# A change to a kernel

A Trainium2 kernel in Tile for eight cores. Each change is traced through the code before it is run; then its result is given, and at the end why.

## The inputs

From the reference program:

~~~python
kernel_name = 'mk_adj_preln_d1_adj_r2_1a02b4'
_drawn_inputs = setup_float32
def setup_float32(seed: int=0):
    np.random.seed(seed)
    _w = jnp.asarray
    def _rec_inputs():
        import jax
        import jax.numpy as jnp
        _gk = jax.random.key(0)
        x = -0.0002928 + 1 * jax.random.normal(jax.random.fold_in(_gk, 1), (16, 512, 256), jnp.float32)
        _a = jax.random.bernoulli(jax.random.fold_in(_gk, 2), 0.03125, (512, 512))
        _a = jnp.logical_or(_a, jnp.swapaxes(_a, -1, -2))
        _a = jnp.logical_or(_a, jnp.eye(512, dtype=bool))
        _af = _a.astype(jnp.float32)
        adj = _af
        return (x, adj)
    x, adj = _rec_inputs()
    def _L0_gnn_setup():
        import jax, jax.numpy as jnp
        import numpy as np
        B, N, D, H = (4, 1024, 256, 8)
        HD = D // H
        key = jax.random.key(0)
        ks = jax.random.split(key, 10)
        x = jax.random.normal(ks[0], (B, N, D), dtype=jnp.float32)
        adj = (jax.random.uniform(ks[1], (N, N)) < 0.1).astype(jnp.float32)
        s = 1.0 / np.sqrt(D)
        Wq = jax.random.normal(ks[2], (D, D), dtype=jnp.float32) * s
        Wk = jax.random.normal(ks[3], (D, D), dtype=jnp.float32) * s
        Wv = jax.random.normal(ks[4], (D, D), dtype=jnp.float32) * s
        Wo = jax.random.normal(ks[5], (D, D), dtype=jnp.float32) * s
        bq = jnp.zeros((D,), jnp.float32)
        bk = jnp.zeros((D,), jnp.float32)
        bv = jnp.zeros((D,), jnp.float32)
        bo = jnp.zeros((D,), jnp.float32)
        return {'x': x, 'adj': adj, 'Wq': Wq, 'bq': bq, 'Wk': Wk, 'bk': bk, 'Wv': Wv, 'bv': bv, 'Wo': Wo, 'bo': bo}
    _L0_gnn_all = _L0_gnn_setup()
    _L0_gnn_in = {k: v for k, v in _L0_gnn_all.items() if k in ('Wq', 'bq', 'Wk', 'bk', 'Wv', 'bv', 'Wo', 'bo')}
    del _L0_gnn_all
    return {'x': x, 'adj': adj, 'L0_gnn_Wq': _L0_gnn_in['Wq'], 'L0_gnn_bq': _L0_gnn_in['bq'], 'L0_gnn_Wk': _L0_gnn_in['Wk'], 'L0_gnn_bk': _L0_gnn_in['bk'], 'L0_gnn_Wv': _L0_gnn_in['Wv'], 'L0_gnn_bv': _L0_gnn_in['bv'], 'L0_gnn_Wo': _L0_gnn_in['Wo'], 'L0_gnn_bo': _L0_gnn_in['bo']}
def setup_float32(seed=0):
    import zlib
    import numpy as np
    out = dict(_drawn_inputs(seed))
    spreads = {'L0_gnn_bq': (0.0, 0.8),
     'L0_gnn_bk': (0.0, 0.8),
     'L0_gnn_bv': (0.0, 0.1),
     'L0_gnn_bo': (0.0, 0.1)}
    factors = {}
    for name, (base, spread) in spreads.items():
        noise = np.random.default_rng([zlib.crc32(name.encode()), seed]).standard_normal(out[name].shape)
        drawn = base * np.exp(spread * noise) if base else spread * noise
        out[name] = jnp.asarray(drawn.astype(out[name].dtype))
    for name, factor in factors.items():
        out[name] = (out[name] * factor).astype(out[name].dtype)
    return out
def setup_inputs():
    return {k: jnp.asarray(v).astype(jnp.bfloat16) for k, v in setup_float32(0).items()}
~~~

## The kernel

This version passes the check below.

~~~python
import math
import concourse.bass as bass
import concourse.tile as tile
from concourse import masks, mybir
from concourse.libnrt import (
    PhysicalAddress,
    get_dma_mask_from_physical,
    logical_to_physical_core_id,
)
BF16 = mybir.dt.bfloat16
F32 = mybir.dt.float32
ACT = mybir.ActivationFunctionType
ALU = mybir.AluOpType
ENG = mybir.EngineType
NB, N, D, H, HD = 2, 512, 256, 8, 32
QC = 2
QN = N // QC
SCALE = 1.0 / math.sqrt(HD)
EPS = 1e-5
def input_shard_spec():
    return {"x": (("core_a", "core_b", "hbm"), None, None)}
def bcast(ap, axis, n):
    shape = list(ap.shape)
    return ap.unsqueeze(axis).broadcast_to([*shape[:axis], n, *shape[axis:]])
def root_of(arm):
    phys = logical_to_physical_core_id(arm.logical - arm.logical % 8, arm.node_id_4)
    return phys, PhysicalAddress.from_phys(phys, node_id=arm.node_id_4)
def kernel(tc: tile.TileContext, ins: dict, outs: list) -> None:
    nc = tc.nc
    x, adj = ins["x"], ins["adj"]
    out = outs[0]
    with (
        tc.sbuf_pool(name="const", bufs=1) as cp,
        tc.sbuf_pool(name="work", bufs=1) as wp,
        tc.psum_pool(name="ps", bufs=3) as ps,
        tc.psum_pool(name="acc", bufs=1) as pacc,
    ):
        xs = cp.tile([128, NB, 4, D], BF16, name="xs")
        w = {}
        for k in ("q", "k", "v", "o"):
            w[k] = cp.tile([128, 2, D], BF16, name="w" + k)
        brow = cp.tile([6, 128], BF16, name="brow")
        bob = cp.tile([128, D], BF16, name="bob")
        adjs = cp.tile([128, 4, N], BF16, name="adjs")
        nc.sync.dma_start(out=xs[:, 0], in_=x[0].rearrange("(p t) f -> p t f", t=4))
        nc.scalar.dma_start(out=w["q"][:], in_=ins["L0_gnn_Wq"][:, :].rearrange("(c p) e -> p c e", p=128))
        nc.scalar.dma_start(out=w["k"][:], in_=ins["L0_gnn_Wk"][:, :].rearrange("(c p) e -> p c e", p=128))
        for i, k in enumerate(("q", "k", "v")):
            nc.sync.dma_start(out=brow[2 * i : 2 * i + 2, :], in_=ins["L0_gnn_b" + k][:].rearrange("(c p) -> c p", p=128))
        nc.sync.dma_start(out=w["v"][:], in_=ins["L0_gnn_Wv"][:, :].rearrange("(c p) e -> p c e", p=128))
        nc.sync.dma_start(out=adjs[:], in_=adj[:, :].rearrange("(p t) k -> p t k", t=4))
        nc.sync.dma_start(out=xs[:, 1], in_=x[1].rearrange("(p t) f -> p t f", t=4))
        nc.sync.dma_start(out=w["o"][:], in_=ins["L0_gnn_Wo"][:, :].rearrange("(c p) e -> p c e", p=128))
        nc.sync.dma_start(out=bob[:], in_=ins["L0_gnn_bo"][:].unsqueeze(0).broadcast_to([128, D]))
        ident = cp.tile([128, 128], BF16, name="ident")
        masks.make_identity(nc, ident[:])
        ones = cp.tile([128, 32], BF16, name="ones")
        nc.vector.memset(ones[:], 1.0)
        epst = cp.tile([128, 1], F32, name="epst")
        nc.vector.memset(epst[:], EPS)
        pb = ps.tile([128, 6], BF16, tag="s", name="pb")
        nc.tensor.transpose(pb[:], brow[:], ident[:6, :6])
        bcol = cp.tile([128, 6], F32, name="bcol")
        nc.vector.tensor_copy(bcol[:], pb[:])
        bvc = cp.tile([128, 2], BF16, name="bvc")
        nc.vector.tensor_copy(bvc[:], pb[:, 4:6])
        qT = cp.tile([128, 2, NB, N], BF16, name="qT")
        kT = cp.tile([128, 2, NB, N], BF16, name="kT")
        vv = cp.tile([128, NB, 4, D], BF16, name="vv")
        adjT = cp.tile([128, 4, N], BF16, name="adjT")
        def layernorm(b):
            st = wp.tile([128, 4, 6], F32, name=f"st{b}")
            mv = wp.tile([128, 4, 2], F32, name=f"mv{b}")
            for t in range(4):
                nc.vector.bn_stats(out=st[:, t, :], in_=xs[:, b, t, :])
                nc.vector.bn_aggr(out=mv[:, t, :], in_=st[:, t, :])
            rstd = wp.tile([128, 4], F32, name=f"rstd{b}")
            nc.scalar.activation(out=rstd[:], in_=mv[:, :, 1], func=ACT.Ln, bias=epst[:], scale=1.0)
            nc.scalar.activation(out=rstd[:], in_=rstd[:], func=ACT.Exp, scale=-0.5)
            h = wp.tile([128, 4, D], BF16, name=f"h{b}")
            for t in range(4):
                nc.vector.tensor_scalar(
                    out=h[:, t, :], in0=xs[:, b, t, :], scalar1=mv[:, t, 0:1], scalar2=rstd[:, t : t + 1],
                    op0=ALU.subtract, op1=ALU.mult,
                )
            hT = wp.tile([128, 2, N], BF16, name=f"hT{b}")
            pt = ps.tile([128, 2, N], BF16, tag="s", name=f"pt{b}")
            for t in range(4):
                for c in range(2):
                    nc.tensor.transpose(pt[:, c, t * 128 : (t + 1) * 128], h[:, t, c * 128 : (c + 1) * 128], ident[:])
            nc.vector.tensor_scalar_max(hT[:], pt[:], 0.0)
            return hT
        def qkv(b, hT):
            for t in range(2):
                p = ps.tile([128, 2, N], F32, tag="s", name=f"pqk{b}{t}")
                for i, k in enumerate(("q", "k")):
                    for c in range(2):
                        nc.tensor.matmul(
                            p[:, i, :], w[k][:, c, t * 128 : (t + 1) * 128], hT[:, c, :], start=c == 0, stop=c == 1
                        )
                nc.scalar.activation(out=qT[:, t, b, :], in_=p[:, 0, :], func=ACT.Identity, bias=bcol[:, t : t + 1])
                nc.vector.tensor_scalar_add(kT[:, t, b, :], p[:, 1, :], bcol[:, 2 + t : 3 + t])
            p = ps.tile([128, 4, D], F32, tag="s", name=f"pv{b}")
            for t in range(4):
                for c in range(2):
                    nc.tensor.matmul(
                        p[:, t, :], hT[:, c, t * 128 : (t + 1) * 128], w["v"][:, c, :], start=c == 0, stop=c == 1
                    )
            nc.scalar.copy(out=vv[:, b], in_=p[:])
        def adj_transpose():
            for kt in range(4):
                p = ps.tile([128, N], BF16, tag="s", name=f"pa{kt}")
                for t in range(4):
                    nc.tensor.transpose(p[:, t * 128 : (t + 1) * 128], adjs[:, t, kt::4], ident[:])
                nc.vector.tensor_copy(adjT[:, kt, :], p[:])
        hT0 = layernorm(0)
        qkv(0, hT0)
        adj_transpose()
        hT1 = layernorm(1)
        qkv(1, hT1)
        pbo = ps.tile([128, D], F32, tag="s", name="pbo")
        for c in range(2):
            nc.tensor.matmul(
                pbo[:], bvc[:, c : c + 1].broadcast_to([128, 128]), w["o"][:, c, :], start=c == 0, stop=c == 1
            )
        bo2 = cp.tile([128, D], F32, name="bo2")
        nc.vector.tensor_tensor(out=bo2[:], in0=pbo[:], in1=bob[:], op=ALU.add)
        xb = cp.tile([128, NB, 4, D], F32, name="xb")
        for b in range(NB):
            nc.gpsimd.tensor_tensor(out=xb[:, b], in0=xs[:, b], in1=bcast(bo2[:], 1, 4), op=ALU.add)
        recv = cp.tile([128, 8, NB * QC, 2 * D], BF16, name="recv")
        ys = []
        for b in range(NB):
            for qc in range(QC):
                q0 = qc * QN
                av = pacc.tile([128, 2, QN], F32, name="av")
                sm = pacc.tile([128, 2, QN], F32, name="sm")
                for kt in range(4):
                    for jp in range(2):
                        s = ps.tile([128, 2, 2, QN], F32, tag="s", name="s")
                        for t in range(2):
                            for jj in range(2):
                                j = 2 * jp + jj
                                nc.tensor.matmul(
                                    s[:, jj, t, :],
                                    kT[32 * j : 32 * j + 32, t, b, kt * 128 : (kt + 1) * 128],
                                    qT[32 * j : 32 * j + 32, t, b, q0 : q0 + QN],
                                    start=True, stop=True,
                                )
                        p = wp.tile([128, 2, 2, QN], BF16, tag="p", bufs=4, name="p")
                        nc.scalar.activation(out=p[:], in_=s[:], func=ACT.Exp, scale=SCALE)
                        pv = p[:].rearrange("k a t q -> k (a t) q")
                        nc.vector.tensor_tensor(
                            out=pv, in0=pv, in1=bcast(adjT[:, kt, q0 : q0 + QN], 1, 4), op=ALU.mult
                        )
                        for jj in range(2):
                            j = 2 * jp + jj
                            for t in range(2):
                                nc.tensor.matmul(
                                    av[32 * j : 32 * j + 32, t, :],
                                    vv[:, b, kt, (4 * t + j) * 32 : (4 * t + j) * 32 + 32],
                                    p[:, jj, t, :],
                                    start=kt == 0 and t == 0, stop=kt == 3, skip_group_check=True,
                                )
                            nc.tensor.matmul(
                                sm[32 * j : 32 * j + 32, :, :], ones[:], p[:, jj], start=kt == 0, stop=kt == 3,
                            )
                rs = wp.tile([128, 2, QN], F32, tag="rs", bufs=2, name="rs")
                nc.vector.reciprocal(rs[:], sm[:])
                at = wp.tile([128, 2, QN], BF16, tag="at", bufs=2, name="at")
                nc.vector.tensor_tensor(out=at[:], in0=av[:], in1=rs[:], op=ALU.mult)
                yp = ps.tile([128, 2, D], F32, tag="s", name="yp")
                for i in range(2):
                    for t in range(2):
                        nc.tensor.matmul(
                            yp[:, i, :], at[:, t, i * 128 : (i + 1) * 128], w["o"][:, t, :], start=t == 0, stop=t == 1
                        )
                y = cp.tile([128, 2, D], BF16, name=f"y{b}{qc}")
                nc.vector.tensor_tensor(out=y[:], in0=yp[:], in1=xb[:, b, 2 * qc : 2 * qc + 2, :], op=ALU.add)
                ys.append(y)
        ov = out[:, :, :].rearrange("(r b) (p g i) f -> p r b g (i f)", b=NB, g=QC, i=2)
        with tc.collective(
            replica_groups=[list(range(8))], shared_outs=[recv[:]], sems=NB * QC
        ) as cc:
            for arm in tc.SwitchCoreId([ENG.Pool, ENG.SP]):
                rank = arm.logical % 8
                rphys, rpa = root_of(arm)
                if rank:
                    mask = get_dma_mask_from_physical(int(arm) % 128, rphys)
                    for c in range(NB * QC):
                        cc.remote_dma(
                            recv[:, rank, c, :], ys[c][:].rearrange("p i f -> p (i f)"),
                            remote_sem=cc.sems[c], pid=rpa.pnc, routing_id=rpa.rid, dma_engine_mask=mask,
                        )
                else:
                    cc.wait_entry_barrier(synchronizes=[recv[:]])
                    base = arm.logical
                    total = sum(
                        bin(get_dma_mask_from_physical(logical_to_physical_core_id(base + r, arm.node_id_4), rphys)).count("1")
                        for r in range(1, 8)
                    )
                    for c in range(NB * QC):
                        b, qc = divmod(c, QC)
                        nc.sync.dma_start(out=ov[:, 0, b, qc, :], in_=ys[c][:].rearrange("p i f -> p (i f)"))
                        cc.wait_inc(cc.sems[c], total, acquire=[recv[:, :, c, :]])
                        nc.sync.dma_start(out=ov[:, 1:8, b, qc, :], in_=recv[:, 1:8, c, :])
~~~

## The check

Each version is built for the chip and then run in the instruction-level simulator with its race detector on. The run must end, and the outputs must be finite and agree with the reference within bounds. A version can fail by a data race, a semaphore race, a deadlock, NaN or inf, wrong values, a read of memory that it has not written, or a refusal by the build. The simulator fills memory that was never written with NaN and refuses most reads of bytes that still belong to an earlier tile. Tile gives a tile its slot at its first write; tiles of one tag take their slots in the order in which the code first writes them, while other ready work may be reordered; a deadlock over slots is found when the kernel is built.

## Change 1, to the kernel above

~~~diff
--- before.py
+++ after.py
@@ -1,4 +1,5 @@
 import math
+from collections import defaultdict
 import concourse.bass as bass
 import concourse.tile as tile
 from concourse import masks, mybir
@@ -13,10 +14,11 @@
 ALU = mybir.AluOpType
 ENG = mybir.EngineType
 NB, N, D, H, HD = 2, 512, 256, 8, 32
-QC = 2
-QN = N // QC
 SCALE = 1.0 / math.sqrt(HD)
 EPS = 1e-5
+CHUNKS = [(0, 0, 2), (0, 2, 2), (1, 0, 2), (1, 2, 1), (1, 3, 1)]
+POOL_MASKS = {1, 3, 8, 11}
+PE_MASKS = {5, 7, 10, 13, 31, 30}
 def input_shard_spec():
     return {"x": (("core_a", "core_b", "hbm"), None, None)}
 def bcast(ap, axis, n):
@@ -35,6 +37,7 @@
         tc.psum_pool(name="ps", bufs=3) as ps,
         tc.psum_pool(name="acc", bufs=1) as pacc,
     ):
+        nc.scalar.preload_act_table_set("natural_log_exp_and_others")
         xs = cp.tile([128, NB, 4, D], BF16, name="xs")
         w = {}
         for k in ("q", "k", "v", "o"):
@@ -42,155 +45,335 @@
         brow = cp.tile([6, 128], BF16, name="brow")
         bob = cp.tile([128, D], BF16, name="bob")
         adjs = cp.tile([128, 4, N], BF16, name="adjs")
-        nc.sync.dma_start(out=xs[:, 0], in_=x[0].rearrange("(p t) f -> p t f", t=4))
-        nc.scalar.dma_start(out=w["q"][:], in_=ins["L0_gnn_Wq"][:, :].rearrange("(c p) e -> p c e", p=128))
-        nc.scalar.dma_start(out=w["k"][:], in_=ins["L0_gnn_Wk"][:, :].rearrange("(c p) e -> p c e", p=128))
+        xv = x[:, :, :].rearrange("b (p t) f -> b p t f", t=4)
+        av_ = adj[:, :].rearrange("(p t) k -> p t k", t=4)
+        def load_w(eng, k):
+            eng.dma_start(out=w[k][:], in_=ins["L0_gnn_W" + k][:, :].rearrange("(c p) e -> p c e", p=128))
+        def load_b(eng, i, k):
+            eng.dma_start(out=brow[2 * i : 2 * i + 2, :], in_=ins["L0_gnn_b" + k][:].rearrange("(c p) -> c p", p=128))
+        nc.sync.dma_start(out=xs[:, 0, 0:2], in_=xv[0, :, 0:2])
+        nc.sync.dma_start(out=xs[:, 0, 2:4], in_=xv[0, :, 2:4])
+        load_w(nc.sync, "q")
+        load_w(nc.sync, "k")
         for i, k in enumerate(("q", "k", "v")):
-            nc.sync.dma_start(out=brow[2 * i : 2 * i + 2, :], in_=ins["L0_gnn_b" + k][:].rearrange("(c p) -> c p", p=128))
-        nc.sync.dma_start(out=w["v"][:], in_=ins["L0_gnn_Wv"][:, :].rearrange("(c p) e -> p c e", p=128))
-        nc.sync.dma_start(out=adjs[:], in_=adj[:, :].rearrange("(p t) k -> p t k", t=4))
-        nc.sync.dma_start(out=xs[:, 1], in_=x[1].rearrange("(p t) f -> p t f", t=4))
-        nc.sync.dma_start(out=w["o"][:], in_=ins["L0_gnn_Wo"][:, :].rearrange("(c p) e -> p c e", p=128))
+            load_b(nc.sync, i, k)
+        nc.sync.dma_start(out=adjs[:, 0:2], in_=av_[:, 0:2])
+        load_w(nc.sync, "v")
+        nc.sync.dma_start(out=xs[:, 1], in_=xv[1])
+        nc.sync.dma_start(out=adjs[:, 2:4], in_=av_[:, 2:4])
+        load_w(nc.sync, "o")
         nc.sync.dma_start(out=bob[:], in_=ins["L0_gnn_bo"][:].unsqueeze(0).broadcast_to([128, D]))
+        junk = cp.tile([128, N], BF16, name="junk")
+        nc.vector.memset(junk[:], 0.0)
+        epst = cp.tile([128, 1], F32, name="epst")
+        nc.vector.memset(epst[:], EPS)
         ident = cp.tile([128, 128], BF16, name="ident")
         masks.make_identity(nc, ident[:])
         ones = cp.tile([128, 32], BF16, name="ones")
         nc.vector.memset(ones[:], 1.0)
-        epst = cp.tile([128, 1], F32, name="epst")
-        nc.vector.memset(epst[:], EPS)
-        pb = ps.tile([128, 6], BF16, tag="s", name="pb")
-        nc.tensor.transpose(pb[:], brow[:], ident[:6, :6])
-        bcol = cp.tile([128, 6], F32, name="bcol")
-        nc.vector.tensor_copy(bcol[:], pb[:])
-        bvc = cp.tile([128, 2], BF16, name="bvc")
-        nc.vector.tensor_copy(bvc[:], pb[:, 4:6])
         qT = cp.tile([128, 2, NB, N], BF16, name="qT")
         kT = cp.tile([128, 2, NB, N], BF16, name="kT")
         vv = cp.tile([128, NB, 4, D], BF16, name="vv")
         adjT = cp.tile([128, 4, N], BF16, name="adjT")
-        def layernorm(b):
-            st = wp.tile([128, 4, 6], F32, name=f"st{b}")
-            mv = wp.tile([128, 4, 2], F32, name=f"mv{b}")
-            for t in range(4):
-                nc.vector.bn_stats(out=st[:, t, :], in_=xs[:, b, t, :])
-                nc.vector.bn_aggr(out=mv[:, t, :], in_=st[:, t, :])
-            rstd = wp.tile([128, 4], F32, name=f"rstd{b}")
-            nc.scalar.activation(out=rstd[:], in_=mv[:, :, 1], func=ACT.Ln, bias=epst[:], scale=1.0)
-            nc.scalar.activation(out=rstd[:], in_=rstd[:], func=ACT.Exp, scale=-0.5)
-            h = wp.tile([128, 4, D], BF16, name=f"h{b}")
-            for t in range(4):
-                nc.vector.tensor_scalar(
-                    out=h[:, t, :], in0=xs[:, b, t, :], scalar1=mv[:, t, 0:1], scalar2=rstd[:, t : t + 1],
-                    op0=ALU.subtract, op1=ALU.mult,
-                )
-            hT = wp.tile([128, 2, N], BF16, name=f"hT{b}")
-            pt = ps.tile([128, 2, N], BF16, tag="s", name=f"pt{b}")
-            for t in range(4):
+        negT = cp.tile([128, 4, N], BF16, name="negT")
+        hT = cp.tile([128, NB, 2, N], BF16, name="hT")
+        h = cp.tile([128, NB, 4, D], BF16, name="h")
+        st = cp.tile([128, NB, 4, 6], F32, name="st")
+        mv = cp.tile([128, NB, 4, 2], F32, name="mv")
+        rstd = cp.tile([128, NB, 4], F32, name="rstd")
+        bcol = cp.tile([128, 6], F32, name="bcol")
+        bvc = cp.tile([128, 2], BF16, name="bvc")
+        bo2 = cp.tile([128, D], F32, name="bo2")
+        xb = cp.tile([128, NB, 4, D], F32, name="xb")
+        recv = cp.tile([128, 8, NB * 4, D], BF16, name="recv")
+        yall = cp.tile([128, NB * 4, D], BF16, name="yall")
+        def slot(name, shape, dt=F32):
+            return ps.tile(shape, dt, tag="s", name=name)
+        def ln_stats(b, t):
+            nc.vector.bn_stats(out=st[:, b, t, :], in_=xs[:, b, t, :])
+            nc.vector.bn_aggr(out=mv[:, b, t, :], in_=st[:, b, t, :])
+        def ln_rstd(b, t0, n):
+            r = rstd[:, b, t0 : t0 + n]
+            nc.scalar.activation(out=r, in_=mv[:, b, t0 : t0 + n, 1], func=ACT.Ln, bias=epst[:], scale=1.0)
+            nc.scalar.activation(out=r, in_=r, func=ACT.Exp, scale=-0.5)
+        def ln_apply(eng, b, t):
+            eng.tensor_scalar(
+                out=h[:, b, t, :], in0=xs[:, b, t, :], scalar1=mv[:, b, t, 0:1], scalar2=rstd[:, b, t : t + 1],
+                op0=ALU.subtract, op1=ALU.mult,
+            )
+        def h_transpose(b, g):
+            pt = slot("pt", [128, 2, 256], BF16)
+            for i in range(2):
                 for c in range(2):
-                    nc.tensor.transpose(pt[:, c, t * 128 : (t + 1) * 128], h[:, t, c * 128 : (c + 1) * 128], ident[:])
-            nc.vector.tensor_scalar_max(hT[:], pt[:], 0.0)
-            return hT
-        def qkv(b, hT):
-            for t in range(2):
-                p = ps.tile([128, 2, N], F32, tag="s", name=f"pqk{b}{t}")
-                for i, k in enumerate(("q", "k")):
+                    nc.tensor.transpose(
+                        pt[:, c, i * 128 : (i + 1) * 128], h[:, b, 2 * g + i, c * 128 : (c + 1) * 128], ident[:]
+                    )
+            return pt
+        def hsl(b, g):
+            return hT[:, b, :, g * 256 : (g + 1) * 256]
+        def proj(b, g, which):
+            p = slot("pqk", [128, len(which), 2, 256])
+            for i, k in enumerate(which):
+                for t in range(2):
                     for c in range(2):
                         nc.tensor.matmul(
-                            p[:, i, :], w[k][:, c, t * 128 : (t + 1) * 128], hT[:, c, :], start=c == 0, stop=c == 1
+                            p[:, i, t, :], w[k][:, c, t * 128 : (t + 1) * 128], hT[:, b, c, g * 256 : (g + 1) * 256],
+                            start=c == 0, stop=c == 1,
                         )
-                nc.scalar.activation(out=qT[:, t, b, :], in_=p[:, 0, :], func=ACT.Identity, bias=bcol[:, t : t + 1])
-                nc.vector.tensor_scalar_add(kT[:, t, b, :], p[:, 1, :], bcol[:, 2 + t : 3 + t])
-            p = ps.tile([128, 4, D], F32, tag="s", name=f"pv{b}")
-            for t in range(4):
+            return p
+        def evac(eng, b, g, k, t, p):
+            dst = (qT if k == "q" else kT)[:, t, b, g * 256 : (g + 1) * 256]
+            col = bcol[:, (0 if k == "q" else 2) + t : (1 if k == "q" else 3) + t]
+            if eng is nc.scalar:
+                nc.scalar.activation(out=dst, in_=p, func=ACT.Identity, bias=col)
+            else:
+                nc.vector.tensor_scalar_add(dst, p, col)
+        def v_proj(b, g):
+            p = slot("pv", [128, 2, D])
+            for i in range(2):
+                t = 2 * g + i
                 for c in range(2):
                     nc.tensor.matmul(
-                        p[:, t, :], hT[:, c, t * 128 : (t + 1) * 128], w["v"][:, c, :], start=c == 0, stop=c == 1
-                    )
-            nc.scalar.copy(out=vv[:, b], in_=p[:])
-        def adj_transpose():
+                        p[:, i, :], hT[:, b, c, t * 128 : (t + 1) * 128], w["v"][:, c, :], start=c == 0, stop=c == 1
+                    )
+            nc.vector.tensor_copy(vv[:, b, 2 * g : 2 * g + 2], p[:])
+        def adj_transpose(g, kts):
+            p = slot("pa", [128, len(kts), 256], BF16)
+            for i, kt in enumerate(kts):
+                for j in range(2):
+                    nc.tensor.transpose(p[:, i, j * 128 : (j + 1) * 128], adjs[:, 2 * g + j, kt::4], ident[:])
+            sl = (slice(None), slice(kts[0], kts[-1] + 1), slice(g * 256, (g + 1) * 256))
+            nc.vector.tensor_copy(adjT[sl], p[:])
+        def neg_mask(eng, kt, g):
+            sl = (slice(None), kt, slice(g * 256, (g + 1) * 256))
+            eng.tensor_scalar(
+                out=negT[sl], in0=adjT[sl], scalar1=-1.0, scalar2=1e9, op0=ALU.add, op1=ALU.mult
+            )
+        slots = []
+        first, last = {}, {}
+        for c, (b, t0, nt) in enumerate(CHUNKS):
+            first[c] = len(slots)
             for kt in range(4):
-                p = ps.tile([128, N], BF16, tag="s", name=f"pa{kt}")
-                for t in range(4):
-                    nc.tensor.transpose(p[:, t * 128 : (t + 1) * 128], adjs[:, t, kt::4], ident[:])
-                nc.vector.tensor_copy(adjT[:, kt, :], p[:])
-        hT0 = layernorm(0)
-        qkv(0, hT0)
-        adj_transpose()
-        hT1 = layernorm(1)
-        qkv(1, hT1)
-        pbo = ps.tile([128, D], F32, tag="s", name="pbo")
-        for c in range(2):
-            nc.tensor.matmul(
-                pbo[:], bvc[:, c : c + 1].broadcast_to([128, 128]), w["o"][:, c, :], start=c == 0, stop=c == 1
+                slots += [(c, kt, jp) for jp in range(2)] if nt == 2 else [(c, kt, None)]
+            last[c] = len(slots) - 1
+        S, P, ACC = {}, {}, {}
+        done = defaultdict(int)
+        def members(i):
+            c, kt, jp = slots[i]
+            if jp is None:
+                return [(j, t, (t, j)) for j in range(4) for t in ((0, 1) if j % 2 == 0 else (1, 0))]
+            return [(2 * jp + jj, t, (jj, t)) for t in range(2) for jj in range(2)]
+        def scores(i):
+            c, kt, jp = slots[i]
+            b, t0, nt = CHUNKS[c]
+            qn, q0 = nt * 128, t0 * 128
+            s = slot("s", [128, 2, 1024 // qn // 2, qn])
+            pem = i in PE_MASKS
+            if pem:
+                for a in range(2):
+                    nc.tensor.matmul(
+                        s[:, a], ident[:], bcast(negT[:, kt, q0 : q0 + qn], 1, 512 // qn),
+                        start=True, stop=False, skip_group_check=True,
+                    )
+            for j, t, (a, e) in members(i):
+                nc.tensor.matmul(
+                    s[:, a, e, :],
+                    kT[32 * j : 32 * j + 32, t, b, kt * 128 : (kt + 1) * 128],
+                    qT[32 * j : 32 * j + 32, t, b, q0 : q0 + qn],
+                    start=not pem, stop=True, skip_group_check=pem,
+                )
+            S[i] = s
+        def exps(i):
+            c, kt, jp = slots[i]
+            qn = CHUNKS[c][2] * 128
+            p = wp.tile([128, 2, 512 // qn, qn], BF16, tag="p", bufs=8, name="p")
+            nc.scalar.activation(out=p[:], in_=S.pop(i)[:], func=ACT.Exp, scale=SCALE)
+            P[i] = p
+        def mask(i):
+            if i in PE_MASKS:
+                return
+            c, kt, jp = slots[i]
+            b, t0, nt = CHUNKS[c]
+            qn, q0 = nt * 128, t0 * 128
+            eng = nc.gpsimd if i in POOL_MASKS else nc.vector
+            pv = P[i][:].rearrange("k a t q -> k (a t) q")
+            eng.tensor_tensor(out=pv, in0=pv, in1=bcast(adjT[:, kt, q0 : q0 + qn], 1, 1024 // qn), op=ALU.mult)
+        def attend(i):
+            c, kt, jp = slots[i]
+            b, t0, nt = CHUNKS[c]
+            qn = nt * 128
+            if c not in ACC:
+                ACC[c] = (pacc.tile([128, 2, qn], F32, tag="av", name="av"), pacc.tile([128, 2, qn], F32, tag="sm", name="sm"))
+            av, sm = ACC[c]
+            p = P.pop(i)
+            ms = members(i)
+            for j, t, (a, e) in ms:
+                st0 = done[c, j, "v"] == 0
+                done[c, j, "v"] += 1
+                nc.tensor.matmul(
+                    av[32 * j : 32 * j + 32, t, :],
+                    vv[:, b, kt, (4 * t + j) * 32 : (4 * t + j) * 32 + 32],
+                    p[:, a, e, :],
+                    start=st0, stop=done[c, j, "v"] == 8, skip_group_check=True,
+                )
+            for j in sorted({m[0] for m in ms}):
+                done[c, j, "s"] += 1
+                src = p[:, :, j, :] if jp is None else p[:, j - 2 * jp]
+                nc.tensor.matmul(
+                    sm[32 * j : 32 * j + 32, :, :], ones[:], src, start=done[c, j, "s"] == 1, stop=done[c, j, "s"] == 4,
+                )
+        AT = {}
+        def normalize(c):
+            qn = CHUNKS[c][2] * 128
+            av, sm = ACC[c]
+            rs = wp.tile([128, 2, qn], F32, tag="rs", bufs=2, name="rs")
+            nc.scalar.activation(out=rs[:], in_=sm[:], func=ACT.Ln)
+            nc.scalar.activation(out=rs[:], in_=rs[:], func=ACT.Exp, scale=-1.0)
+            at = wp.tile([128, 2, qn], BF16, tag="at", bufs=2, name="at")
+            nc.vector.tensor_tensor(out=at[:], in0=av[:], in1=rs[:], op=ALU.mult)
+            AT[c] = at
+        def project_out(c):
+            b, t0, nt = CHUNKS[c]
+            at = AT[c]
+            yp = slot("yp", [128, nt, D])
+            for i in range(nt):
+                for t in range(2):
+                    nc.tensor.matmul(
+                        yp[:, i, :], at[:, t, i * 128 : (i + 1) * 128], w["o"][:, t, :], start=t == 0, stop=t == 1
+                    )
+            nc.vector.tensor_tensor(
+                out=yall[:, 4 * b + t0 : 4 * b + t0 + nt], in0=yp[:], in1=xb[:, b, t0 : t0 + nt, :], op=ALU.add
             )
-        bo2 = cp.tile([128, D], F32, name="bo2")
-        nc.vector.tensor_tensor(out=bo2[:], in0=pbo[:], in1=bob[:], op=ALU.add)
-        xb = cp.tile([128, NB, 4, D], F32, name="xb")
-        for b in range(NB):
-            nc.gpsimd.tensor_tensor(out=xb[:, b], in0=xs[:, b], in1=bcast(bo2[:], 1, 4), op=ALU.add)
-        recv = cp.tile([128, 8, NB * QC, 2 * D], BF16, name="recv")
-        ys = []
-        for b in range(NB):
-            for qc in range(QC):
-                q0 = qc * QN
-                av = pacc.tile([128, 2, QN], F32, name="av")
-                sm = pacc.tile([128, 2, QN], F32, name="sm")
-                for kt in range(4):
-                    for jp in range(2):
-                        s = ps.tile([128, 2, 2, QN], F32, tag="s", name="s")
-                        for t in range(2):
-                            for jj in range(2):
-                                j = 2 * jp + jj
-                                nc.tensor.matmul(
-                                    s[:, jj, t, :],
-                                    kT[32 * j : 32 * j + 32, t, b, kt * 128 : (kt + 1) * 128],
-                                    qT[32 * j : 32 * j + 32, t, b, q0 : q0 + QN],
-                                    start=True, stop=True,
-                                )
-                        p = wp.tile([128, 2, 2, QN], BF16, tag="p", bufs=4, name="p")
-                        nc.scalar.activation(out=p[:], in_=s[:], func=ACT.Exp, scale=SCALE)
-                        pv = p[:].rearrange("k a t q -> k (a t) q")
-                        nc.vector.tensor_tensor(
-                            out=pv, in0=pv, in1=bcast(adjT[:, kt, q0 : q0 + QN], 1, 4), op=ALU.mult
-                        )
-                        for jj in range(2):
-                            j = 2 * jp + jj
-                            for t in range(2):
-                                nc.tensor.matmul(
-                                    av[32 * j : 32 * j + 32, t, :],
-                                    vv[:, b, kt, (4 * t + j) * 32 : (4 * t + j) * 32 + 32],
-                                    p[:, jj, t, :],
-                                    start=kt == 0 and t == 0, stop=kt == 3, skip_group_check=True,
-                                )
-                            nc.tensor.matmul(
-                                sm[32 * j : 32 * j + 32, :, :], ones[:], p[:, jj], start=kt == 0, stop=kt == 3,
-                            )
-                rs = wp.tile([128, 2, QN], F32, tag="rs", bufs=2, name="rs")
-                nc.vector.reciprocal(rs[:], sm[:])
-                at = wp.tile([128, 2, QN], BF16, tag="at", bufs=2, name="at")
-                nc.vector.tensor_tensor(out=at[:], in0=av[:], in1=rs[:], op=ALU.mult)
-                yp = ps.tile([128, 2, D], F32, tag="s", name="yp")
-                for i in range(2):
-                    for t in range(2):
-                        nc.tensor.matmul(
-                            yp[:, i, :], at[:, t, i * 128 : (i + 1) * 128], w["o"][:, t, :], start=t == 0, stop=t == 1
-                        )
-                y = cp.tile([128, 2, D], BF16, name=f"y{b}{qc}")
-                nc.vector.tensor_tensor(out=y[:], in0=yp[:], in1=xb[:, b, 2 * qc : 2 * qc + 2, :], op=ALU.add)
-                ys.append(y)
-        ov = out[:, :, :].rearrange("(r b) (p g i) f -> p r b g (i f)", b=NB, g=QC, i=2)
+        def residual_bias():
+            pbo = slot("pbo", [128, D])
+            for c in range(2):
+                nc.tensor.matmul(
+                    pbo[:], bvc[:, c : c + 1].broadcast_to([128, 128]), w["o"][:, c, :], start=c == 0, stop=c == 1
+                )
+            nc.vector.tensor_tensor(out=bo2[:], in0=pbo[:], in1=bob[:], op=ALU.add)
+        def residual(b, g):
+            nc.gpsimd.tensor_tensor(
+                out=xb[:, b, 2 * g : 2 * g + 2], in0=xs[:, b, 2 * g : 2 * g + 2], in1=bcast(bo2[:], 1, 2), op=ALU.add
+            )
+        warm = slot("warm", [128, 2, N])
+        for i in range(8):
+            nc.tensor.matmul(warm[:, 0, :], junk[:, :128], junk[:], start=True, stop=True)
+        ln_stats(0, 0)
+        ln_stats(0, 1)
+        ln_rstd(0, 0, 2)
+        ln_stats(0, 2)
+        ln_apply(nc.vector, 0, 0)
+        ln_apply(nc.vector, 0, 1)
+        ln_stats(0, 3)
+        ln_rstd(0, 2, 2)
+        pt0 = h_transpose(0, 0)
+        nc.scalar.activation(out=hsl(0, 0)[:, 0], in_=pt0[:, 0], func=ACT.Relu)
+        nc.vector.tensor_scalar_max(hsl(0, 0)[:, 1], pt0[:, 1], 0.0)
+        ln_apply(nc.vector, 0, 2)
+        ln_apply(nc.vector, 0, 3)
+        pb = slot("pb", [128, 6], BF16)
+        nc.tensor.transpose(pb[:], brow[:], ident[:6, :6])
+        nc.vector.tensor_copy(bcol[:], pb[:])
+        p0 = proj(0, 0, "qk")
+        for t in range(2):
+            evac(nc.scalar, 0, 0, "q", t, p0[:, 0, t])
+            evac(nc.vector, 0, 0, "k", t, p0[:, 1, t])
+        pt1 = h_transpose(0, 1)
+        nc.vector.tensor_scalar_max(hsl(0, 1), pt1[:], 0.0)
+        scores(0)
+        adj_transpose(0, [0, 1])
+        scores(1)
+        side = defaultdict(list)
+        def at_step(i, fn, *args):
+            side[i].append((fn, args))
+        def k_half1():
+            p = proj(0, 1, "k")
+            for t in range(2):
+                evac(nc.vector, 0, 1, "k", t, p[:, 0, t])
+        def q_half1():
+            p = proj(0, 1, "q")
+            for t in range(2):
+                evac(nc.vector, 0, 1, "q", t, p[:, 0, t])
+        def h1(g):
+            pt = h_transpose(1, g)
+            nc.vector.tensor_scalar_max(hsl(1, g), pt[:], 0.0)
+        def proj1(g, k):
+            p = proj(1, g, k)
+            for t in range(2):
+                evac(nc.vector, 1, g, k, t, p[:, 0, t])
+        at_step(0, k_half1)
+        at_step(0, v_proj, 0, 0)
+        at_step(1, v_proj, 0, 1)
+        at_step(1, adj_transpose, 0, [2, 3])
+        at_step(2, neg_mask, nc.vector, 2, 0)
+        at_step(2, neg_mask, nc.vector, 3, 0)
+        at_step(4, q_half1)
+        at_step(4, adj_transpose, 1, [0, 1])
+        at_step(5, adj_transpose, 1, [2, 3])
+        at_step(6, nc.vector.tensor_copy, bvc[:], bcol[:, 4:6])
+        at_step(6, residual_bias)
+        at_step(6, neg_mask, nc.vector, 1, 1)
+        at_step(6, residual, 0, 0)
+        at_step(6, residual, 0, 1)
+        at_step(7, ln_stats, 1, 0)
+        at_step(7, ln_stats, 1, 1)
+        at_step(8, neg_mask, nc.vector, 2, 1)
+        at_step(8, ln_stats, 1, 2)
+        at_step(8, ln_stats, 1, 3)
+        at_step(8, ln_rstd, 1, 0, 4)
+        for t in range(4):
+            at_step(9, ln_apply, nc.gpsimd, 1, t)
+        at_step(11, h1, 0)
+        at_step(12, h1, 1)
+        at_step(12, proj1, 0, "q")
+        at_step(12, proj1, 0, "k")
+        at_step(13, proj1, 1, "k")
+        at_step(13, v_proj, 1, 0)
+        at_step(14, neg_mask, nc.gpsimd, 3, 1)
+        at_step(14, v_proj, 1, 1)
+        at_step(17, proj1, 1, "q")
+        at_step(15, residual, 1, 0)
+        at_step(15, residual, 1, 1)
+        n = len(slots)
+        due = defaultdict(list)
+        for i, (c, kt, jp) in enumerate(slots):
+            lag = 3 if i in POOL_MASKS else 1
+            when = i + lag
+            if c:
+                when = max(when, first[c] + (3 if CHUNKS[c][2] == 2 else 2))
+            due[when].append(i)
+        norm_at = {last[c] + 2: c for c in range(len(CHUNKS))}
+        out_at = {last[c] + 3: c for c in range(len(CHUNKS))}
+        for i in range(n + 4):
+            if i + 2 < n:
+                scores(i + 2)
+            if i < n:
+                exps(i)
+            if i in norm_at:
+                normalize(norm_at[i])
+            if i < n:
+                mask(i)
+            for k in due[i]:
+                attend(k)
+            if i in out_at:
+                project_out(out_at[i])
+            for fn, args in side[i]:
+                fn(*args)
+        ov = out[:, :, :].rearrange("(r b) (p t) f -> p r b t f", b=NB, t=4)
         with tc.collective(
-            replica_groups=[list(range(8))], shared_outs=[recv[:]], sems=NB * QC
+            replica_groups=[list(range(8))], shared_outs=[recv[:]], sems=len(CHUNKS)
         ) as cc:
             for arm in tc.SwitchCoreId([ENG.Pool, ENG.SP]):
                 rank = arm.logical % 8
                 rphys, rpa = root_of(arm)
                 if rank:
-                    mask = get_dma_mask_from_physical(int(arm) % 128, rphys)
-                    for c in range(NB * QC):
+                    em = get_dma_mask_from_physical(int(arm) % 128, rphys)
+                    for c, (b, t0, nt) in enumerate(CHUNKS):
+                        u = 4 * b + t0
                         cc.remote_dma(
-                            recv[:, rank, c, :], ys[c][:].rearrange("p i f -> p (i f)"),
-                            remote_sem=cc.sems[c], pid=rpa.pnc, routing_id=rpa.rid, dma_engine_mask=mask,
+                            recv[:, rank, u : u + nt, :].rearrange("p t f -> p (t f)"),
+                            yall[:, u : u + nt, :].rearrange("p t f -> p (t f)"),
+                            remote_sem=cc.sems[c], pid=rpa.pnc, routing_id=rpa.rid, dma_engine_mask=em,
                         )
                 else:
                     cc.wait_entry_barrier(synchronizes=[recv[:]])
@@ -199,8 +382,8 @@
                         bin(get_dma_mask_from_physical(logical_to_physical_core_id(base + r, arm.node_id_4), rphys)).count("1")
                         for r in range(1, 8)
                     )
-                    for c in range(NB * QC):
-                        b, qc = divmod(c, QC)
-                        nc.sync.dma_start(out=ov[:, 0, b, qc, :], in_=ys[c][:].rearrange("p i f -> p (i f)"))
-                        cc.wait_inc(cc.sems[c], total, acquire=[recv[:, :, c, :]])
-                        nc.sync.dma_start(out=ov[:, 1:8, b, qc, :], in_=recv[:, 1:8, c, :])
+                    for c, (b, t0, nt) in enumerate(CHUNKS):
+                        u = 4 * b + t0
+                        nc.sync.dma_start(out=ov[:, 0, b, t0 : t0 + nt, :], in_=yall[:, u : u + nt, :])
+                        cc.wait_inc(cc.sems[c], total, acquire=[recv[:, :, u : u + nt, :]])
+                        nc.sync.dma_start(out=ov[:, 1:8, b, t0 : t0 + nt, :], in_=recv[:, 1:8, u : u + nt, :])
~~~

### Trace

1. The hunks, in order.
 - Constants: `QC` and `QN` go. `CHUNKS` has five chunks, `POOL_MASKS = {1, 3, 8, 11}`, `PE_MASKS = {5, 7, 10, 13, 31, 30}`.
 - An activation-table preload is added, and the loads are split and reissued on sync.
 - Per-batch tiles become `h`, `hT`, `st`, `mv`, `rstd` with an `NB` axis. `negT`, `yall` and `junk` are new.
 - Helpers are rewritten on half-batches. PSUM tag `s` has 3 slots, and tags `av` and `sm` have 1 each.
 - Scores may carry an additive mask from `negT`. Reciprocal becomes Ln then Exp.
 - A software pipeline over `slots` replaces the loops.
 - The collective uses five semaphores and slices of `yall` and `recv`.

2. PSUM space. The largest `s` tile is `[128, 2, 2, 256]` F32, 4096 bytes, or 2 banks. Three slots take 6 banks, and `av` and `sm` at 2048 bytes take one each. The total is 8 of 8. The one-tile chunk gives `[128, 2, 4, 128]`, again 4096 bytes. `warm` is `[128, 2, 512]`, 4096 bytes. It fits.

3. Slot table. Chunks 0, 1 and 2 have 8 slots each (0-7, 8-15, 16-23). Chunks 3 and 4 have 4 each (24-27, 28-31), so `n = 32`. Slot 5 is (0, kt 2, jp 1), slot 7 is (0, 3, 1), slot 10 is (1, 1, 0), slot 13 is (1, 2, 1), and slots 30 and 31 are chunk 4 with kt 2 and 3.

4. Is `negT` written before each read? `scores(5)` runs at step 3 and `scores(7)` at step 5. They read kt 2 and 3, half 0, written at step 2 from `adjT` of step 1. `scores(10)` at step 8 reads kt 1, half 1, written at step 6 from `adj_transpose(1, [0, 1])` of step 4. `scores(13)` at step 11 reads kt 2, half 1, written at step 8. `scores(30)` reads that half too, and `scores(31)` at step 29 reads kt 3, half 1, written on gpsimd at step 14. All six reads are covered.

5. Keys, queries, values. `scores(4)` at step 2 needs `kT` columns 256 up, and `k_half1` ran at step 0. `scores(8)` at step 6 needs q half 1, from step 4. `scores(16)` at step 14 needs batch 1 q and k half 0, from step 12. `scores(20)` at step 18 needs k half 1, from step 13. `scores(24)` at step 22 needs q half 1, from step 17. `attend(0)` at step 1 needs `vv` kt 0, from step 0, and `attend(4)` at step 5 needs kt 2, from step 1. `attend(16)` at step 19 has values from steps 13 and 14. `mask(4)` at step 4 reads `adjT` kt 2, from step 1, and `mask(8)` at step 8 reads half 1, from step 4. Closed.

6. Accumulator lifetime. Chunk 0: slot 1 is attended at 4, slot 3 at 6, slot 7 at 8; `norm_at` gives 9. Chunk 1 starts no earlier than `first[c] + 3` = 11; slot 11 falls at 14 and slot 15 at 16, with norm at 17. Chunk 2 runs 19 to 24, norm 25. Chunk 3 starts at 26, ends at 28, norm 29. Chunk 4 starts at 30, slot 31 at 32, norm 33, output 34, inside `range(n + 4)` = 0..35. Each new `av`/`sm` is first written after the previous norm is traced, so the single buffers do not form a cycle.

7. Slot order on tag `s`. Before the loop `s0`, `pa`, `s1` are taken; at step 0 `s2` takes the slot that the copy out of `pa` frees. `exps(0)` frees one for `k_half1`. At step i after `exps(i)` only `s(i+1)` and `s(i+2)` are live, leaving one slot through which side tiles pass, each evacuated directly. At step 12 four side tiles pass (`pt`, q, k, plus none held). Tag `p` has 8 buffers; at step 11 slots 8 to 11 are live, four. No cycle.

8. Accumulation bits. In `attend`, `st0` is true for the first matmul per (chunk, j). It clears bank × quadrant j, so the other `t` overwrites on its first matmul; for odd j in a one-tile chunk `t = 1` goes first, which works alike. The count reaches 4 kt × 2 t = 8, matching `== 8`. `stop` falls only on the eighth, while the passing code sets it for both t. The PSUM page says the last flag has no effect on hardware, and `skip_group_check=True` is present. `sm` gets 4 matmuls, matching `== 4`.

9. Additive mask. The identity matmul starts `s[:, a]`, 512 columns, exactly one bank, for both a. Broadcast count is 512 // 256 = 2 or 512 // 128 = 4. Scores then use `start=not pem`, false, and add. Masked entries hold about -1e9, exp gives 0; unmasked add (1 - 1)·1e9 = 0. Values hold. Slots outside `PE_MASKS` use start per region; the cleared bits belong to completed regions.

10. Row tiles and banks: do different row tiles write one bank? For two-tile chunks the index is `(jj, t)`, so among the score matmuls bank jj pairs with rows 32(2jp + jj) only. For one-tile chunks it is `(t, j)`, giving (row, bank) order (0,0), (0,1), (32,1), (32,0), (64,0), (64,1), (96,1), (96,0). The second and third matmuls hit bank 1 of the same slot from row groups 0 and 32, on all four output quadrants. The Trainium skill's PSUM page says that two TensorE writes from different row tiles of one tiling mode into one bank × quadrant raise a collision, and queue order alone does not separate them. Nothing printed puts a wait between them. On silicon this is a real hazard. Whether the simulator reports it is not settled by the lines: destinations are disjoint columns for slots 24 to 29, so values stay right there, and MATMULs complete in issue order.

11. Slots 30 and 31 add the full-height identity before 32-row matmuls in the same bank. They use overlapping rows, and the accumulation follows program order. Values hold.

12. Shapes. `p[:, :, j, :]` is [128, 2, 128], matching `sm[32j.., :, :]`. For two-tile chunks `p[:, j - 2*jp]` is [128, 2, 256], N = 512. `exps` uses 512 // qn = 2 or 4, as `s` does with 1024 // qn // 2. `bcol` columns are 0+t for q and 2+t for k. `bvc` is copied from `bcol[:, 4:6]` at step 6, before `residual_bias`.

13. Engines. gpsimd operands such as `P`, `adjT`, `h`, `xs`, `bo2`, `xb` and `negT` are SBUF. `ln_apply` on gpsimd uses `mv` and `rstd`, in SBUF. The Relu split has ScalarE and VectorE reading one bank of `pt0`. Same-bank access by two engines within a tensor is serialized, so this closes.

14. Normalisation. `adj` includes the identity, so `sm` is positive and Ln is finite; Exp of its negative is the reciprocal within the shipped table error, small beside bf16. The first `Ln` of `rstd` has `EPS` as bias.

15. `residual(0, *)` at step 6 precedes `project_out(0)` at 10; `residual(1, *)` at 15 precedes chunk 2's output at 26. Chunks cover `yall` rows 0-1, 2-3, 4-5, 6, 7, all eight.

16. Collective. `sems=len(CHUNKS)` is 5, and every sender uses `cc.sems[c]` once. The root waits for `total` per semaphore before reading `recv[:, 1:8, u:u+nt]`, the same rows the senders write. `ov` with `t=4` maps row 4p + t, as the loads do. Tensor sizes agree.

17. Weighing. Data flow, slots, bits and semaphores all close. The riskiest new access is the one-tile `scores` writing one bank from four row groups; its values close by `start=not pem` on finished or disjoint columns, but its concurrency is closed by no line. If the check models row-tile collisions, the failure is a PSUM bank conflict at slot 24. The forecast is a pass, with that reservation.

Verdict before the run: it passes the check (chance of passing: 66 in 100).

### Result

The version failed with a data race.

~~~text
concourse.bass_interp.WorkerRaceCondition: Worker process crashed during simulation: 1 (exit code 1), 2 (exit code 1), 3 (exit code 1), 4 (exit code 1), 5 (exit code 1), 6 (exit code 1), 7 (exit code 1), 8 (exit code 1)
Worker 1 raised bass_rust.PsumBankConflict: PSUM bank conflict (core 0): PE WRITE(s_683) and the earlier PE WRITE(s_683) both use PSUM bank 1, partitions 0-31, and nothing orders them: the earlier instruction is PE instruction #662 and engine PE is only synchronized with PE instructions through #594. PSUM collision: two Tensor Engine matmuls from different row tiles (stationary operands at SBUF partitions 0 and 32, tiling mode 32x128) write the same PSUM bank quadrant (partitions 0-127 and 0-127) without ordering. The PE array runs different row tiles of one tiling mode concurrently; on trn2 t [cut]
Prior Instruction I-685 :  PE Matmult out=[dt.float32@s_683_set+512:[[1024, 128], [1, 128]]] in=[dt.bfloat16@qT_139_set+1792:[[2048, 32], [1, 128]], dt.bfloat16@kT_140_set+1536:[[2048, 32], [1, 128]]] start_tensor_calc=True stop_tensor_calc=True tile_size=(32, 128) tile_position=(0, 0) ldweights=False  layer=timed_kernel
Current Instruction I-686 :  PE Matmult out=[dt.float32@s_683_set+640:[[1024, 128], [1, 128]]] in=[dt.bfloat16@qT_139_set+67328:[[2048, 32], [1, 128]], dt.bfloat16@kT_140_set+67072:[[2048, 32], [1, 128]]] start_tensor_calc=True stop_tensor_calc=True tile_size=(32, 128) tile_position=(32, 0) ldweights=False  layer=timed_kernel
Prior Instruction Traceback:
File "kernel.py", line 349, in kernel
scores(i + 2)
File "kernel.py", line 179, in scores
nc.tensor.matmul(
~~~

## Trying a fix

Step 10 found it: slot 24, whose `(t, j)` layout sends I-685 (row tile 0) and I-686 (row tile 32) into bank 1 of `s_683`, columns 512 and 640. Splitting one-tile chunks by `jp` gives each bank one row tile; the message's end is cut.

~~~diff
--- before.py
+++ after.py
@@ -19,5 +19,5 @@
 CHUNKS = [(0, 0, 2), (0, 2, 2), (1, 0, 2), (1, 2, 1), (1, 3, 1)]
 POOL_MASKS = {1, 3, 8, 11}
-PE_MASKS = {5, 7, 10, 13, 31, 30}
+PE_MASKS = {5, 7, 10, 13, 36, 37, 38, 39}
 def input_shard_spec():
     return {"x": (("core_a", "core_b", "hbm"), None, None)}
@@ -155,5 +155,5 @@
             first[c] = len(slots)
             for kt in range(4):
-                slots += [(c, kt, jp) for jp in range(2)] if nt == 2 else [(c, kt, None)]
+                slots += [(c, kt, jp) for jp in range(2)]
             last[c] = len(slots) - 1
         S, P, ACC = {}, {}, {}
@@ -161,6 +161,4 @@
         def members(i):
             c, kt, jp = slots[i]
-            if jp is None:
-                return [(j, t, (t, j)) for j in range(4) for t in ((0, 1) if j % 2 == 0 else (1, 0))]
             return [(2 * jp + jj, t, (jj, t)) for t in range(2) for jj in range(2)]
         def scores(i):
@@ -187,6 +185,6 @@
             c, kt, jp = slots[i]
             qn = CHUNKS[c][2] * 128
-            p = wp.tile([128, 2, 512 // qn, qn], BF16, tag="p", bufs=8, name="p")
-            nc.scalar.activation(out=p[:], in_=S.pop(i)[:], func=ACT.Exp, scale=SCALE)
+            p = wp.tile([128, 2, 2, qn], BF16, tag="p", bufs=8, name="p")
+            nc.scalar.activation(out=p[:], in_=S.pop(i)[:, :, 0:2], func=ACT.Exp, scale=SCALE)
             P[i] = p
         def mask(i):
@@ -198,5 +196,5 @@
             eng = nc.gpsimd if i in POOL_MASKS else nc.vector
             pv = P[i][:].rearrange("k a t q -> k (a t) q")
-            eng.tensor_tensor(out=pv, in0=pv, in1=bcast(adjT[:, kt, q0 : q0 + qn], 1, 1024 // qn), op=ALU.mult)
+            eng.tensor_tensor(out=pv, in0=pv, in1=bcast(adjT[:, kt, q0 : q0 + qn], 1, 4), op=ALU.mult)
         def attend(i):
             c, kt, jp = slots[i]
@@ -219,5 +217,5 @@
             for j in sorted({m[0] for m in ms}):
                 done[c, j, "s"] += 1
-                src = p[:, :, j, :] if jp is None else p[:, j - 2 * jp]
+                src = p[:, j - 2 * jp]
                 nc.tensor.matmul(
                     sm[32 * j : 32 * j + 32, :, :], ones[:], src, start=done[c, j, "s"] == 1, stop=done[c, j, "s"] == 4,
~~~

Each bank of `s` now takes row tile 2jp + jj alone, as in chunks 0 to 2. Chunks 3 and 4 become slots 24-31 and 32-39; norms fall at 33 and 41, and the counts stay 8 and 4. Slots 36 to 39 are the old 30 and 31. PSUM stays at 8 banks, and exps reads only written columns. What remains is a fault in the tail or collective that the first message hid. Chance of passing: 87 in 100.

The patched version passed the check.

The passing run bears out the row-tile cause. The patch cures the fault by layout and adds no wait; it was not run on a chip. It gives up packing: chunks 3 and 4 take 16 slots instead of 8, each using half of its bank columns. "Alone" in the forecast leaves out the slots in `PE_MASKS` (5, 7, 10, 13 and 36 to 39), where the full-height identity matmul also writes the bank. No run tested the new `PE_MASKS` numbers alone.

## Why change 1 failed

The deciding rule stands in the Trainium skill's PSUM page: two TensorE writes from different row tiles of one tiling mode may not meet in one bank × quadrant, and queue order does not keep them apart. Before the change, bank `jj` of `s` belonged to row group `2 * jp + jj` alone. On a chip, the page measured error 1004 at four or more fp32 columns per matmul, and these write 128.

The trace in hindsight. Step 10 cited the right rule, then set it aside with "Whether the simulator reports it is not settled" and "MATMULs complete in issue order". Neither disjoint columns nor completion order helps against a rule per bank × quadrant. The check fails a version on a data race, so an unordered pair that no line closes called for a forecast of failure. "Values stay right" also lacks support, since the page reports an error at this width.

Step 11 closed slots 30 and 31 on values alone. Their score matmuls used the same `(t, j)` layout, so the same conflict is likely there; the failing run stopped before them. Step 17 forecast a pass over a risk that it said no line closed.

Step 7 counts "four side tiles" at step 12, but `h1`, `"q"` and `"k"` take three. The `stop` difference in step 8 is real; the patched version keeps `== 8` and passes.

To carry over. When a change repacks matmuls with 32-row operands, list for each PSUM bank which row groups write it. Two different row groups of one tiling mode in one bank quadrant with neither a wait nor an explicit drain between them is a conflict, even with disjoint columns and one in-order queue.
